# A change to a kernel

A Trainium2 kernel in raw Bass. Each change is traced through the code before it is run; then its result is given, and at the end why.

## The inputs

From the reference program:

~~~python
kernel_name = 'mk_conv_attn_hybrid_d2_conv_nhwc256_r2_672dbb'
~~~

The reference program's inputs, by name, type and shape:

~~~text
x: float32 [4, 32, 32, 128]
L0_conv_v_w: float32 [128, 256]
L0_conv_v_b: float32 [256]
L0_conv_qd_w: float32 [128, 144]
L0_conv_qd_b: float32 [144]
L0_conv_qs_w: float32 [128, 72]
L0_conv_qw_w: float32 [128, 72]
L0_conv_qw_b: float32 [72]
L0_conv_out_w: float32 [256, 128]
L0_conv_out_b: float32 [128]
L0_conv_prior: float32 [1, 1, 1, 1, 9, 2]
L0_conv_dscale: float32 [1, 1, 1, 8, 1, 1]
L1_attn_W_x: float32 [256, 128]
L1_attn_b_x: float32 [256]
L1_attn_W_slice: float32 [32, 32]
L1_attn_b_slice: float32 [32]
L1_attn_W_temp: float32 [1, 32]
L1_attn_b_temp: float32 [1]
L1_attn_W_out: float32 [128, 256]
L1_attn_b_out: float32 [128]
L1_ffn_Wr: float32 [128, 8]
L1_ffn_br: float32 [8]
L1_ffn_ln_g: float32 [8, 128]
L1_ffn_ln_b: float32 [8, 128]
L1_ffn_W1: float32 [8, 128, 512]
L1_ffn_b1: float32 [8, 512]
L1_ffn_W2: float32 [8, 512, 128]
L1_ffn_b2: float32 [8, 128]
~~~

## The kernel

This version passes the check below. Parts that the changes do not touch are left out, as marked.

~~~python
from contextlib import ExitStack
from collections import namedtuple
import concourse.bass as bass
from concourse import mybir
F32 = mybir.dt.float32
I32 = mybir.dt.int32
U32 = mybir.dt.uint32
ALU = mybir.AluOpType
ACT = mybir.ActivationFunctionType
AX = mybir.AxisListType.X
P = 128
B, HH, WW, C = 4, 32, 32, 128
N = HH * WW
NT = N // P
# ... lines 15 to 19 left out
HALF_ROWS = 64
# ... lines 21 to 39 left out
HG, S, DH = 4, 32, 32
LOG_NEG_LOG_EPS = 2.625792
EPS = 1e-5
E, HID = 8, 512
# ... lines 44 to 66 left out
PE_STEPS = {9: ("turn_tn",), 10: ("xpT0",), 11: ("xpT1",), 12: ("temps",), 13: ("xp0",), 15: ("xp1",),
            18: ("logits0",), 19: ("logits1",), 20: ("logits2",), 21: ("logits3",), 23: ("turn_e0",),
            25: ("turn_e1",), 26: ("sums",), 27: ("M",), 28: ("out",), 35: ("turn_xt",), 36: ("router",),
            43: ("ranks",), 44: ("turn_gate",), 45: ("b2",)}
ACT_STEPS = {5: ("std",), 9: ("tnT",), 10: ("xpT0",), 11: ("xpT1",), 18: ("logits0",), 19: ("logits1",),
             20: ("logits2",), 21: ("logits3", "exp0"), 23: ("e0", "exp1"), 25: ("e1",), 27: ("M",),
             31: ("std1",), 35: ("xt",), 36: ("std2",), 38: ("exp",), 44: ("gateT",)}
DVE_STEPS = {3: ("stats",), 6: ("normalise",), 8: ("bout",), 12: ("temps",), 13: ("recip0",), 14: ("xp0",),
             15: ("recip1",), 16: ("xp1",), 18: ("logits0",), 19: ("logits1", "max0"), 20: ("logits2",),
             21: ("logits3", "max1"), 25: ("norms",), 26: ("bdE",), 28: ("add",), 29: ("stats1",),
             32: ("normalise1",), 34: ("stats2",), 36: ("top",), 38: ("normalise2",), 40: ("gates",), 43: ("rows",),
             44: ("columns0",), 45: ("b2",), 46: ("columns1",), 47: ("columns2",)}
# ... lines 79 to 141 left out
def share_of(slot, first, slots, count):
    at = slot - first
    return range(count * at // slots, count * (at + 1) // slots) if 0 <= at < slots else range(0)
def conv_attn_moe(nc, t_in, out):
    x_d = t_in["x"].rearrange("b h w c -> (b h w) c").rearrange("(b t p) c -> b p t c", t=NT, p=P)
    out_d = out.rearrange("b h w c -> (b h w) c").rearrange("(b t p) c -> b p t c", t=NT, p=P)
    with ExitStack() as ctx:
        def sb(name, shape, dt=F32):
            return ctx.enter_context(nc.sbuf_tensor(name, shape, dt))
        def sem(name):
            return ctx.enter_context(nc.semaphore(name))
        s = namedtuple("Events", EVENTS.split())(*[sem(n) for n in EVENTS.split()])
        rows_loaded = (s.rows_even, s.rows_odd)
        values_loaded = (s.values_even, s.values_odd)
        rows_dram = nc.dram_tensor("set_rows", [B, P, G * KINDS * SETS], F32, kind="Internal").ap()
        sorted_dram = nc.dram_tensor("sorted_rows", [ROWS * P, C], F32, kind="Internal").ap()
        expert_dram = nc.dram_tensor("expert_rows", [ROWS * P, C], F32, kind="Internal").ap()
        values_dram = nc.dram_tensor("group_values", [B, G, N, GC], F32, kind="Internal").ap()
        ident = sb("ident", [P, P])
        gn_avg = sb("gn_avg", [P, P])
        head_mask = sb("head_mask", [P, P])
        head_pick = sb("head_pick", [P, P])
        wq = sb("wq", [C, COLS])
        wv = sb("wv", [C, G * GC])
        qbias = sb("qbias", [P, COLS])
        vbias = sb("vbias", [P, G * GC])
        prior_b = sb("prior_b", [P, K, 2])
        dscale_b = sb("dscale_b", [P, G])
        outw = sb("outw", [P, G, C])
        outb_b = sb("outb_b", [P, C])
        boutb_b = sb("boutb_b", [P, C])
        bx_b = sb("bx_b", [P, 256])
        bx_col = sb("bx_col", [P, 2])
        bslice_raw = sb("bslice_raw", [P, 1])
        bslice_col = sb("bslice_col", [P, 1])
        btemp_col = sb("btemp_col", [P, 1])
        wxT = sb("wxT", [C, 256])
        woutT = sb("woutT", [P, 2, C])
        ws_bd = sb("ws_bd", [P, P])
        wt_col = sb("wt_col", [P, 1])
        wt_bd = sb("wt_bd", [P, P])
        wr = sb("wr", [C, E])
        br_b = sb("br_b", [P, E])
        lngT = sb("lngT", [C, E])
# ... lines 186 to 192 stand in the diff
        pos = sb("pos", [P, 2, SET_TILES * K])
        row_i = sb("row_i", [P, 2], I32)
        row_f = sb("row_f", [P, 1])
        pick = sb("pick", [P, NV])
        past = sb("past", [P, NA - 1])
        lane = sb("lane", [P, NA - 2])
        count = sb("count", [P, GRID])
        zeros = sb("zeros", [P, P])
        ones = sb("ones", [P, P])
        earlier = sb("earlier", [P, P])
        before_e = sb("before_e", [P, E, E])
        full_tiles = sb("full_tiles", [P, E])
        x_tok = sb("x_tok", [P, TILES, C])
        rw = sb("rw", [P, 2, KINDS, SETS])
        vd = sb("vd", [P, 2, GRID, GC])
        ysb = sb("ysb", [P, DEPTH, CHUNK, NU, GRID])
        xsb = sb("xsb", [P, DEPTH, CHUNK, NV, GRID])
        asb = sb("asb", [P, GRID, NI, AM])
        osp = sb("osp", [P, 2, NI, NU, NJ * AM])
        REGION = 11776
        region = sb("region", [P, REGION])
        at = [0]
        def part(n):
            at[0] += n
            assert at[0] <= REGION, at[0]
            return region[:, at[0] - n:at[0]]
        xwide = part(N + 8)
        xnorm = xwide[:, 0:N]
        xdiff = part(N)
        v_flat = part(NT * G * GC)
        v_sb = v_flat.rearrange("p (t m) -> p t m", t=NT)
        q_flat = part(4 * QN)[0:SETS, :]
        q_all = q_flat.rearrange("p (q g i a k) -> p q g i a k", q=4, g=G, i=NI, a=NA)
        turn_flat = part(G * KINDS * P)
        turn_in = turn_flat.rearrange("p (g r i n) -> p g r i n", g=G, r=KINDS, i=NI)
        ring_flat = ring[:, :, :, :].rearrange("p r w n -> p (r w n)")
        rowstage = ring_flat[:, 0:G * KINDS * SETS].rearrange("p (g r n) -> p g r n", g=G, r=KINDS)
        row_diff = ring_flat[:, G * KINDS * SETS:G * KINDS * SETS + N]
        stage = picked[:, :, :].rearrange("p m c -> p (m c)")[:, 0:8 * P]
        wx_raw = stage[:, 0:2 * P].rearrange("p (h c) -> p h c", h=2)
        wout_raw = stage[:, 2 * P:4 * P]
        ws_raw = stage[:, 4 * P:5 * P]
        lng = stage[0:E, 5 * P:6 * P]
        lnb = stage[0:E, 6 * P:7 * P]
        b1_raw = stage[0:EJ, 7 * P:8 * P]
        early = asb[:, :, :, :].rearrange("p x i n -> p (x i n)")
        wd_raw = early[:, 0:2 * G * K]
        bd_raw = early[:, 2 * G * K:4 * G * K]
        pos_n = SET_TILES * K
        pos_i = early[:, 4 * G * K:4 * G * K + 2 * pos_n].bitcast(I32).rearrange("p (d n) -> p d n", d=2)
        grid_i = early[:, 4 * G * K + 2 * pos_n:4 * G * K + 2 * pos_n + GRID].bitcast(I32)
        at[0] = 0
        tn_tok = part(NT * C).rearrange("p (t c) -> p t c", t=NT)
        tnT = part(N)
        xpT = part(2 * N).rearrange("p (h n) -> p h n", h=2)
        Slices = namedtuple("Slices", "temp rtemp xp_tok eT e_tok bdE Msb")
        def slices(temp, rtemp, xp_tok, eT, e_tok, bdE, Msb):
            return Slices(temp, rtemp, xp_tok.rearrange("p (t c) -> p t c", t=NT),
                          eT.rearrange("p (h n) -> p h n", h=2), e_tok.rearrange("p (t c) -> p t c", t=NT),
                          bdE.rearrange("p (h n) -> p h n", h=2), Msb.rearrange("p (h n) -> p h n", h=2))
        woven_slices = slices(part(512), part(512), part(NT * 256), part(2 * N), part(NT * 256), part(2 * P), part(2 * P))
        x_flat = xsb[:, :, :, :, :].rearrange("p d s v x -> p (d s v x)")
        y_flat = ysb[:, :, :, :, :].rearrange("p d s u y -> p (d s u y)")
        last_slices = slices(y_flat[:, 0:512], y_flat[:, 512:1024], x_flat[:, 0:2 * N], x_flat[:, 2 * N:4 * N],
                             x_flat[:, 4 * N:6 * N], y_flat[:, 1024:1024 + 2 * P], y_flat[:, 1024 + 2 * P:1024 + 4 * P])
# ... lines 258 to 264 stand in the diff
        row_marks = part(TOP * NT * E).rearrange("p (c t e) -> p c t e", c=TOP, e=E)
        tile_marks = part(E * E).rearrange("p (i e) -> p i e", e=E)
        owner = part(ROWS * E).rearrange("p (i e) -> p i e", e=E)
        owner_col = part(ROWS * HJ * E).rearrange("p (i j e) -> p i j e", j=HJ, e=E)
        assert at[0] <= REGION - ROWS * C - ROWS * P - 2 * HID
        at[0] = REGION - ROWS * C - ROWS * P - 2 * HID
        xsT = part(ROWS * P).rearrange("p (i n) -> p i n", i=ROWS)
        hT = part(2 * HID).rearrange("p (r j n) -> p r j n", r=2, j=HJ)
        rows_in = region[:, REGION - ROWS * C:REGION].rearrange("p (i c) -> p i c", i=ROWS)
        assert at[0] <= REGION - ROWS * C
        last_rows = x_flat[:, 0:ROWS * C].rearrange("p (i c) -> p i c", i=ROWS)
        last_xsT = x_flat[:, ROWS * C:ROWS * (C + P)].rearrange("p (i n) -> p i n", i=ROWS)
        resident = asb[:, :, :, :].rearrange("p x i n -> p (x i n)")[:, 0:E * 2 * HID]\
            .rearrange("p (e w n) -> p e w n", e=E, w=2)
        tail_ring = tuple(buffer.rearrange("p (w n) -> p w n", w=2) for buffer in (
            vd[:, 0, :, :].rearrange("p x c -> p (x c)"), vd[:, 1, :, :].rearrange("p x c -> p (x c)"),
            osp[:, 0, :, :, :].rearrange("p i u n -> p (i u n)")[:, 0:2 * HID],
            osp[:, 1, :, :, :].rearrange("p i u n -> p (i u n)")[:, 0:2 * HID]))
        def rows_of_tile(b, i):
            return rows_in[:, i, :] if b < B - 1 else last_rows[:, i, :]
        def row_chunk(b, q):
            return (rows_in if b < B - 1 else last_rows)[:, CHUNKS[q]:CHUNKS[q + 1], :]
        def turned_rows(b, i):
            return xsT[:, i, :] if b < B - 1 else last_xsT[:, i, :]
        gn_stats = sb("gn_stats", [P, 2, 6])
        gn_mv = sb("gn_mv", [P, 2])
        gn_diff = sb("gn_diff", [P, 1])
        gn_mean = sb("gn_mean", [P, 1])
        gn_spread = sb("gn_spread", [P, 1])
        gn_std = sb("gn_std", [P, 1])
        gn_r = sb("gn_r", [P, 1])
        f_stats = sb("f_stats", [P, NT, 6])
        f_mv = sb("f_mv", [P, NT, 2])
        f_sd = sb("f_sd", [P, NT])
        f_r = sb("f_r", [P, NT])
        norms = sb("norms", [P, NT, 4])
        a_max = sb("a_max", [P, 2])
        a_nmax = sb("a_nmax", [P, 2])
        a_sum = sb("a_sum", [P, 2])
        a_rs = sb("a_rs", [P, 2])
        a_norm = sb("a_norm", [P, 2])
        a_rn = sb("a_rn", [P, 2])
        a_sc = sb("a_sc", [P, 2])
        gate = sb("gate", [P, NT, E])
        gate2 = sb("gate2", [P, NT, E])
        chosen = sb("chosen", [P, TOP, NT, E])
        marks = sb("marks", [P, NT + 1, E])
        by_two = sb("by_two", [P, NT + 2, E])
        by_four = sb("by_four", [P, NT + 4, E])
        tile_count = sb("tile_count", [P, E])
        first_tile = sb("first_tile", [P, E])
        row_f32 = sb("row_f32", [P, TOP * NT])
        row_no = sb("row_no", [P, 2, TOP * NT], U32)
        reached = sb("reached", [P, ROWS, E + 1])
        owner_f = sb("owner_f", [P, ROWS])
        owner_no = sb("owner_no", [P, 2, ROWS], I32)
        scale_col = sb("scale_col", [P, 2, ROWS])
        shift_col = sb("shift_col", [P, 2, ROWS])
        b1_col = sb("b1_col", [P, 2, ROWS, HJ])
        g_w = sb("g_w", [P, 2, TOP, NT])
        rl = sb("rl", [P, NT, E])
        top_v = sb("top_v", [P, NT, 8])
        top_i = sb("top_i", [P, NT, 8], U32)
        top_f = sb("top_f", [P, NT, 2])
        g_d = sb("g_d", [P, NT])
        g_e = sb("g_e", [P, NT])
        g_den = sb("g_den", [P, NT])
        ps = ctx.enter_context(nc.psum_tensor("ps", [P, 8, 512], F32))
        def grid_of(bank):
            return ps[:, bank, 512 - GRID:512]
        def units_of(bank):
            return ps[:, bank + 1, 512 - GRID:512]
        PRODUCT_BANK = (4, 0, 2, 4, 0, 2, 4, 0, 2, 0)
        POSITIONS_MADE, EARLY_CLEAR, TURN_CLEAR, EDGE_CLEAR, ALL_MADE = 9, 10, 13, 14, 22
        def pcol(bank, t):
            return ps[:, bank + t // 4, (t % 4) * P:(t % 4 + 1) * P]
        def two(bank):
            return ps[:, bank:bank + 2, :].rearrange("p a n -> p (a n)")
        def image(b):
            return x_tok[:, b * NT:(b + 1) * NT, :]
        def bank_of(b, use):
            return 6 if b < B - 1 else (4, 2, 0)[use % 3]
        def hidden_bank(b, i):
            return 6 if b < B - 1 else i % 4
        def expert_bank(b, i):
            return 7 if b < B - 1 else 4 + i % 2
        def ring_of(b, i):
            r = i % RING
            return r, b * len(range(r, ROWS, RING)) + i // RING + 1
        def ring_part(b, i, w):
# ... lines 355 to 360 stand in the diff
            return 6 if b else 6 - 2 * h
        def project_bank(ig):
            return 6 if ig < IMAGES_GROUPS - 1 else 4
        def rows_of(ig):
            return rowstage[:, ig, :, :] if ig < 2 else rw[:, ig % 2, :, :]
        def wait_rows(eng, ig):
            if ig < 2:
                eng.wait_ge(s.rows_copied, 1)
            else:
                eng.wait_ge(rows_loaded[ig % 2], 16 * (ig // 2))
        def chunk_of(ch):
            cc = ch % len(CHUNK_SETS)
            return ch // len(CHUNK_SETS), CHUNK_FIRST[cc], CHUNK_SETS[cc]
        def wait_taken(eng, slots):
            eng.wait_ge(s.a_taken, slots - LIFTED[slots])
            if LIFTED[slots]:
                eng.wait_ge(s.a_lifted, LIFTED[slots])
        def first_column(n):
            at = n % GROUP_SLOTS
            return NV * sum(sum(PAIRS, ())[:at]), NV * PAIRS[at // PARTS][at % PARTS]
        def own_wait(eng):
            eng.sem_inc(s.own_wait, 1)
        block = ctx.enter_context(nc.Block())
        loads = {"conv": 0, "rest": 0}
        @block.sync
        def _(sp):
            def load(dst, src, which="rest"):
                loads[which] += 1
                sp.dma_start(dst, src).then_inc(s.weights_loaded if which == "rest" else s.conv_weights_loaded, 16)
            def bc(ap, n, rows=P):
                return ap.rearrange("(o n) -> o n", o=1).broadcast_to([rows, n])
            def load_conv_weights():
                nk = G * K
                load(wd_raw, t_in["L0_conv_qd_w"], "conv")
                load(wq[:, 2 * nk:3 * nk], t_in["L0_conv_qs_w"], "conv")
                load(wq[:, 3 * nk:4 * nk], t_in["L0_conv_qw_w"], "conv")
                load(wv[:, :], t_in["L0_conv_v_w"], "conv")
                load(bd_raw, bc(t_in["L0_conv_qd_b"], 2 * nk), "conv")
                load(prior_b[:, :, :].rearrange("p k d -> p (k d)"),
                     bc(t_in["L0_conv_prior"].rearrange("a b c d k x -> (a b c d k x)"), 2 * K), "conv")
                load(dscale_b[:, :], bc(t_in["L0_conv_dscale"].rearrange("a b c g k x -> (a b c g k x)"), G), "conv")
                load(qbias[:, 3 * nk:4 * nk], bc(t_in["L0_conv_qw_b"], nk), "conv")
                load(outb_b[:, :], bc(t_in["L0_conv_out_b"], C), "conv")
                for j in range(4):
                    load(outw[j * GC:(j + 1) * GC, :, :],
                         t_in["L0_conv_out_w"].rearrange("(g c) o -> c g o", g=G), "conv")
                sp.wait_ge(s.constants_made, EARLY_CLEAR)
                load(vbias[0:1, :], bc(t_in["L0_conv_v_b"], G * GC, 1), "conv")
            def load_other_weights():
                load(wx_raw, t_in["L1_attn_W_x"].rearrange("(h p) c -> p h c", p=P))
                load(wout_raw, t_in["L1_attn_W_out"])
                for h in range(HG):
                    load(ws_raw[h * S:(h + 1) * S, :].rearrange("p (j d) -> p j d", j=HG),
                         t_in["L1_attn_W_slice"].rearrange("g (o d) -> g o d", o=1).broadcast_to([S, HG, DH]))
                load(lng, t_in["L1_ffn_ln_g"])
                load(lnb, t_in["L1_ffn_ln_b"])
                load(b1_raw, t_in["L1_ffn_b1"].rearrange("e (j p) -> (e j) p", p=P))
                load(boutb_b[:, :], bc(t_in["L1_attn_b_out"], C))
                load(bx_b[:, :], bc(t_in["L1_attn_b_x"], 256))
                with nc.allow_non_contiguous_dma(reason="bias columns of a few hundred numbers"):
                    load(bx_col[:, :], t_in["L1_attn_b_x"].rearrange("(h p) -> p h", p=P))
                    for h in range(HG):
                        load(bslice_raw[h * S:(h + 1) * S, :], t_in["L1_attn_b_slice"].rearrange("(p o) -> p o", o=1))
                        load(wt_col[h * S:(h + 1) * S, :], t_in["L1_attn_W_temp"].rearrange("o p -> p o"))
# ... lines 425 to 431 stand in the diff
                  .then_inc(s.rows_zeroed, 16)
            def store_values(b):
                sp.wait_ge(s.columns_biased, COLUMN_STEPS * b + 1)
                sp.wait_ge(s.values_copied, (NT - 1) * (b + 1))
                for g in range(G):
                    sp.dma_start(values_dram[b][g].rearrange("(t p) c -> p t c", p=P),
                                 v_sb[:, :, g * GC:(g + 1) * GC]).then_inc(s.values_stored, 16)
            def store_rows(b):
                sp.wait_ge(s.rows_copied, TURN_STEPS * (b + 1))
                sp.dma_start(rows_dram[b], rowstage.rearrange("p g r n -> p (g r n)")).then_inc(s.rows_stored, 16)
            def load_rows_of(ig):
                b, g = ig // G, ig % G
                if ig == 2 or g == 0:
                    sp.wait_ge(s.rows_stored, 16 * (b + 1))
                if ig >= 4:
                    sp.wait_ge(s.x_away, len(CHUNK_SETS) * (ig - 1))
                    sp.wait_ge(s.y_ready, NU * len(CHUNK_SETS) * (ig - 1))
                sp.dma_start(rw[:, ig % 2, :, :].rearrange("p r n -> p (r n)"),
                             rows_dram[b][:, g * KINDS * SETS:(g + 1) * KINDS * SETS])\
                  .then_inc(rows_loaded[ig % 2], 16)
            def load_values(ig):
                b, g = ig // G, ig % G
                if g == 0:
                    sp.wait_ge(s.values_stored, 16 * G * (b + 1))
                if ig >= 2:
                    sp.wait_ge(s.out_summed, ig - 1)
                for j in range(4):
                    sp.dma_start(vd[j * GRID:(j + 1) * GRID, ig % 2, :, :].rearrange("p x c -> p (x c)"),
                                 values_dram[b][g].rearrange("(y x) c -> y (x c)", x=GRID))\
                      .then_inc(values_loaded[ig % 2], 16)
            def store_image(b):
                sp.wait_ge(s.rows_added, TOP * NT * (b + 1))
                sp.dma_start(out_d[b], image(b)).then_inc(s.image_stored, 16)
            def load_weights(b, i):
                r, fills = ring_of(b, i)
                if i == 0:
                    sp.wait_ge(s.tiles_ready, b + 1)
                if i >= RING:
                    sp.wait_ge(s.expert_summed, ROWS * b + i - RING + 1)
                elif b:
                    sp.wait_ge(s.expert_summed, ROWS * b)
                e = sp.value_load(owner_no[0:1, b % 2, i:i + 1], min_val=0, max_val=E - 1)
                sp.dma_start(ring_part(b, i, 0), t_in["L1_ffn_W1"][bass.ds(e, 1), :, :].rearrange("e d h -> d (e h)"))\
                  .then_inc(ring_loaded[r], 16)
                sp.dma_start(ring_part(b, i, 1).rearrange("p (j d) -> p j d", j=HJ),
                             t_in["L1_ffn_W2"][bass.ds(e, 1), :, :].rearrange("e (j p) d -> p (e j) d", p=P))\
                  .then_inc(ring_loaded[r], 16)
            def load_experts():
                sp.wait_ge(s.out_summed, IMAGES_GROUPS)
                for e in range(E):
                    sp.dma_start(resident[:, e, 0, :], t_in["L1_ffn_W1"][e]).then_inc(s.experts_resident, 16)
                    sp.dma_start(resident[:, e, 1, :].rearrange("p (j d) -> p j d", j=HJ),
                                 t_in["L1_ffn_W2"][e].rearrange("(j p) d -> p j d", p=P))\
# ... lines 485 to 543 left out
        def _(pl):
            pl.memset(ident[:, :], 0.0).then_inc(s.constants_made, 1)
            pl.memset(gn_avg[:, :], 1.0 / GN_GROUP).then_inc(s.constants_made, 1)
            pl.wait_ge(s.constants_made, 2)
            pl.affine_select(out=ident[:, :], in_=ident[:, :], compare_op=ALU.not_equal, fill=1.0, base=0,
# ... lines 549 to 568 left out
            for u in range(NU):
                other = slice((1 - u) * NV * K, (2 - u) * NV * K)
                pl.memset(turn_in[:, :, 2 + u, :, other], 0.0).then_inc(s.constants_made, 1)
            pl.memset(xwide[:, N:N + 8], 0.0).then_inc(s.constants_made, 1)
# ... lines 573 to 653 left out
        def _(pe):
            later_steps = [later for slot in range(SLOTS) for later in prep_steps(PE_PREP, slot)]
            def prepare(b, step):
# ... lines 657 to 662 left out
                if step == 0:
                    pe.wait_ge(s.x_first_loaded if b == 0 else s.x_rest_loaded, 16 if b == 0 else 16 * (B - 1))
                    for t in range(NT):
                        last = pe.transpose(pcol(6, t), x_tok[:, b * NT + t, :], ident[:, :])
# ... lines 667 to 698 left out
                else:
# ... lines 700 to 702 left out
                    for m in range(2 * KINDS):
                        g, r = 2 * h + m // KINDS, m % KINDS
                        last = pe.transpose(ps[:, turn_bank(b, h) + m // KINDS, r * SETS:(r + 1) * SETS],
                                            turn_in[0:SETS, g, r, :, :].rearrange("p i n -> p (i n)"),
                                            ident[0:SETS, 0:SETS])
# ... lines 708 to 713 left out
            def turn_weights():
                pe.wait_ge(s.weights_loaded, 16 * loads["rest"])
                pe.wait_ge(s.group_std, 2)
                for h in range(2):
                    pe.transpose(ps[:, 6, h * P:(h + 1) * P], wx_raw[:, h, :], ident[:, :])
                    last = pe.transpose(ps[:, 6, (2 + h) * P:(3 + h) * P], wout_raw[:, h * P:(h + 1) * P], ident[:, :])
                last.then_inc(s.weights_turned, 1)
                pe.transpose(ps[:, 7, 0:P], ws_raw, ident[:, :])
                pe.transpose(ps[:, 7, P:P + E], lng, ident[0:E, 0:E])
                pe.transpose(ps[:, 7, P + E:P + 2 * E], lnb, ident[0:E, 0:E])
                pe.transpose(ps[:, 7, 2 * P:2 * P + EJ], b1_raw, ident[0:EJ, 0:EJ]).then_inc(s.ffn_turned, 1)
            def products(n):
# ... lines 726 to 729 left out
                for q in range(pairs):
                    for j in range(NJ):
                        col = (before + q) * NJ + j
                        for i in range(NI):
                            rows = slice(HALF_ROWS * i, HALF_ROWS * i + HALF_ROWS)
                            last = pe.matmul(ps[64 * j:64 * j + 64, bank + i, NV * GRID * q:NV * GRID * (q + 1)],
                                             ysb[rows, ch % DEPTH, col, :, :].rearrange("p u y -> p (u y)"),
                                             xsb[rows, ch % DEPTH, col, :, :].rearrange("p v x -> p (v x)"),
# ... lines 738 to 740 left out
            def contract(ig):
# ... lines 742 to 744 left out
                for k in range(xs):
                    for d in range(4):
                        for j in range(4):
                            rows, jc = slice(32 * j, 32 * j + 32), (j + d) % 4
                            x = jc * xs + k
                            last = pe.matmul(ps[32 * jc:32 * jc + 32, j, 0:NI * AM], vd[rows, ig % 2, x, :],
                                             asb[rows, x, :, :].rearrange("p i n -> p (i n)"),
                                             start=(k == 0), stop=(k == xs - 1), skip_group_check=True)
                last.then_inc(s.out_summed, 1)
            def project(ig):
                pe.wait_ge(s.out_copied, 4 * (ig + 1))
                for t in range(NT):
                    last = pe.matmul(pcol(project_bank(ig), t), osp[:, ig % 2, t // 4, t // 2 % 2, t % 2 * P:(t % 2 + 1) * P],
# ... lines 758 to 821 left out
            def attend(b, step):
                woven = b < B - 1
                if step == "turn_tn":
# ... lines 825 to 830 left out
                    for t in range(NT):
                        last = pe.transpose(pcol(bank_of(b, 0), t), tn_tok[:, t, :], ident[:, :])
                    last.then_inc(s.tn_turned, 1)
                elif step in ("xpT0", "xpT1"):
# ... lines 835 to 838 left out
                    for c in range(2):
                        last = pe.matmul(ps[:, bank_of(b, 1 + h) + c, :], wxT[:, h * P:(h + 1) * P],
                                         tnT[:, c * 512:(c + 1) * 512], start=True, stop=True)
                    last.then_inc(s.xpT_summed, 1)
                elif step == "temps":
                    pe.wait_ge(s.xpT_copied, 2 * b + 2)
                    for i in range(4):
                        h, c = i // 2, i % 2
                        last = pe.matmul(ps[32 * i:32 * i + 32, bank_of(b, 3), :],
# ... lines 848 to 850 left out
                elif step in ("xp0", "xp1"):
# ... lines 852 to 857 left out
                    for t in range(4):
                        last = pe.matmul(ps[:, bank_of(b, 4 + half) + t // 2, (t % 2) * 256:(t % 2 + 1) * 256],
# ... lines 860 to 862 left out
                elif step[:-1] == "logits":
# ... lines 864 to 876 left out
                    bank = bank_of(b, 6 + i)
# ... lines 878 to 880 left out
                elif step in ("turn_e0", "turn_e1"):
# ... lines 882 to 888 left out
                    for t in range(NT):
                        last = pe.transpose(pcol(bank_of(b, 10 + h), t), own(b).eT[:, h, t * P:(t + 1) * P], ident[:, :])
                    last.then_inc(s.e_turned, 1)
                elif step == "sums":
                    pe.wait_ge(s.e_copied, 2 * b + 2)
                    for h in range(2):
                        for t in range(NT):
                            last = pe.matmul(ps[:, bank_of(b, 12), h * P:(h + 1) * P], own(b).xp_tok[:, t, h * P:(h + 1) * P],
                                             own(b).e_tok[:, t, h * P:(h + 1) * P], start=(t == 0), stop=(t == NT - 1))
                    last.then_inc(s.slice_sums, 1)
                elif step == "M":
                    pe.wait_ge(s.bdE_done, b + 1)
                    for h in range(2):
                        last = pe.matmul(ps[:, bank_of(b, 13), h * P:(h + 1) * P], own(b).bdE[:, h, :], woutT[:, h, :],
                                         start=True, stop=True)
                    last.then_inc(s.M_summed, 1)
                elif step == "out":
                    pe.wait_ge(s.M_copied, 2 * b + 2)
                    for t in range(NT):
                        for h in range(2):
                            last = pe.matmul(pcol(bank_of(b, 14), t), own(b).eT[:, h, t * P:(t + 1) * P], own(b).Msb[:, h, :],
                                             start=(h == 0), stop=(h == 1))
                    last.then_inc(s.attn_out, 1)
                elif step == "turn_xt":
                    pe.wait_ge(s.en_chain, 4 * b + 3)
                    pe.wait_ge(s.attn_added, b + 1)
                    for t in range(NT):
                        last = pe.transpose(pcol(bank_of(b, 15), t), tn_tok[:, t, :], ident[:, :])
                    last.then_inc(s.xt_turned, 1)
                elif step == "router":
                    pe.wait_ge(s.xt_copied, b + 1)
                    for t in range(NT):
                        last = pe.matmul(ps[:, bank_of(b, 17), t * E:(t + 1) * E], xtT[:, t * P:(t + 1) * P], wr[:, :],
                                         start=True, stop=True)
                    last.then_inc(s.router_summed, 1)
                elif step == "ranks":
                    pe.wait_ge(s.gate_done, b + 1)
                    pe.wait_ge(s.sort_consts, 6)
                    bank = bank_of(b, 16)
                    pe.matmul(ps[:, bank, 0:(NT + 1) * E], ones[:, :], by_two[:, 1:NT + 2, :].rearrange("p t e -> p (t e)"),
                              start=True, stop=False, skip_group_check=True)
                    pe.matmul(ps[:, bank, 0:NT * E], earlier[:, :], marks[:, 1:NT + 1, :].rearrange("p t e -> p (t e)"),
                              start=False, stop=True, skip_group_check=True).then_inc(s.ranks_summed, 1)
                elif step == "turn_gate":
                    if woven:
# ... lines 934 to 948 stand in the diff
                pe.wait_ge(s.b2_added, b + 1)
                if q == 0 and b == B - 1:
                    pe.wait_ge(s.hidden_ready, ROWS * b)
                    pe.wait_ge(s.expert_copied, ROWS * b)
                elif q >= 2:
                    pe.wait_ge(s.tiles_scaled, TURNS * b + q - 1)
                for i in range(4 * q, min(4 * q + 4, ROWS)):
                    last = pe.transpose(ps[:, 6 + q % 2, i % 4 * P:(i % 4 + 1) * P], rows_of_tile(b, i), ident[:, :])
                last.then_inc(s.tiles_turned, 1)
            def hidden(b, i):
                if b < B - 1:
                    r, fills = ring_of(b, i)
                    pe.wait_ge(ring_loaded[r], 32 * fills)
                    pe.wait_ge(s.tiles_scaled, TURNS * (b + 1))
                    if i:
                        pe.wait_ge(s.hidden_ready, ROWS * b + i)
                else:
                    pe.wait_ge(s.tail_weights_copied, i + 1)
                    pe.wait_ge(s.tiles_scaled, TURNS * b + i // 4 + 1)
                    if i >= 4:
                        pe.wait_ge(s.hidden_ready, ROWS * b + i - 3)
                for j in range(HJ):
                    last = pe.matmul(ps[:, hidden_bank(b, i), j * P:(j + 1) * P], ring_part(b, i, 0)[:, j * P:(j + 1) * P],
                                     turned_rows(b, i), start=True, stop=True)
                last.then_inc(s.hidden_summed, 1)
            def finish(b, i):
                pe.wait_ge(s.hidden_ready, ROWS * b + i + 1)
                if b < B - 1:
                    if i:
                        pe.wait_ge(s.expert_copied, ROWS * b + i)
                elif i >= 2:
                    pe.wait_ge(s.expert_copied, ROWS * b + i - 1)
                for j in range(HJ):
                    last = pe.matmul(ps[:, expert_bank(b, i), 0:C], hT[:, i % 2, j, :],
                                     ring_part(b, i, 1)[:, j * P:(j + 1) * P], start=(j == 0), stop=(j == HJ - 1))
                last.then_inc(s.expert_summed, 1)
            def tile(b, i):
                if i < ROWS:
                    hidden(b, i)
                if i:
                    finish(b, i - 1)
            def work(b, slot):
                for step in PE_STEPS.get(slot, ()):
                    attend(b, step)
# ... lines 993 to 1046 left out
        def _(act):
            act.wait_ge(s.small_constants, 1)
            def prepare(b, step):
                if step == 0:
                    act.wait_ge(s.x_transposed, b + 1)
                    act.activation(xnorm, two(6), ACT.Copy).then_inc(s.x_copied, 1)
# ... lines 1053 to 1055 left out
                elif step < COLUMN + NT:
# ... lines 1057 to 1060 left out
                    act.activation(v_sb[:, c, :], ps[:, prep_bank(b, c) + 1, 0:G * GC], ACT.Copy)\
# ... lines 1062 to 1071 left out
                else:
# ... lines 1073 to 1079 left out
                    act.activation(rowstage[:, 2 * h:2 * h + 2, :, :].rearrange("p g r n -> p g (r n)"),
                                   ps[:, bank:bank + 2, 0:KINDS * SETS], ACT.Copy).then_inc(s.rows_copied, 1)
            def turn_weights():
                act.wait_ge(s.weights_turned, 1)
                act.activation(wxT[:, :], ps[:, 6, 0:256], ACT.Copy).then_inc(s.turned_copied, 1)
                act.activation(woutT[:, :, :].rearrange("p h c -> p (h c)"), ps[:, 6, 256:512], ACT.Copy)\
                   .then_inc(s.turned_copied, 1)
                act.wait_ge(s.ffn_turned, 1)
                act.activation(lnbT[:, :], ps[:, 7, P + E:P + 2 * E], ACT.Copy).then_inc(s.ln_cols_copied, 1)
                act.activation(lngT[:, :], ps[:, 7, P:P + E], ACT.Copy).then_inc(s.ln_cols_copied, 1)
                act.activation(ws_bd[:, :], ps[:, 7, 0:P], ACT.Copy).then_inc(s.ln_cols_copied, 1)
                act.activation(b1_turned[:, :], ps[:, 7, 2 * P:2 * P + EJ], ACT.Copy).then_inc(s.ln_cols_copied, 1)
# ... lines 1092 to 1100 left out
            def spread_out(ig):
# ... lines 1102 to 1104 left out
                for m in range(4):
                    j, u = m // 2, m % 2
                    act.activation(osp[:, ig % 2, :, u, :].rearrange("p i (q r) -> p i q r", r=NA)
                                   [:, :, :, NV * j:NV * j + NV],
                                   ps[:, m, 0:NI * AM].rearrange("p (i q v) -> p i q v", i=NI, v=NV),
                                   ACT.Copy).then_inc(s.out_copied, 1)
            def lift(n):
# ... lines 1112 to 1114 left out
                act.activation(asb[:, :, :, first:first + m].rearrange("p x i m -> p i x m"),
                               ps[:, bank:bank + 2, 0:GRID * m].rearrange("p i (m x) -> p i x m", x=GRID),
                               ACT.Copy).then_inc(s.a_lifted, 1)
            def attend(b, step):
                if step == "std":
                    act.wait_ge(s.ln_stats, b + 1)
                    act.activation(f_sd[:, :], f_mv[:, :, 1], ACT.Sqrt, bias=eps_col[:, :]).then_inc(s.ln_std, 1)
                elif step == "tnT":
                    act.wait_ge(s.tn_turned, b + 1)
                    act.activation(tnT, two(bank_of(b, 0)), ACT.Copy).then_inc(s.tnT_copied, 1)
                elif step in ("xpT0", "xpT1"):
                    h = int(step[-1])
                    act.wait_ge(s.xpT_summed, 2 * b + h + 1)
                    act.activation(xpT[:, h, :], two(bank_of(b, 1 + h)), ACT.Identity, bias=bx_col[:, h:h + 1])\
                       .then_inc(s.xpT_copied, 1)
                elif step[:-1] == "logits":
                    i = int(step[-1])
                    h, c = i // 2, i % 2
                    act.wait_ge(s.logits_summed, 4 * b + i + 1)
                    if b and i == 0 and b < B - 1:
                        act.wait_ge(s.expert_stored, 16 * 3 * b)
                    act.activation(own(b).eT[:, h, c * 512:(c + 1) * 512], ps[:, bank_of(b, 6 + i), :], ACT.Identity,
                                   bias=bslice_col[:, :]).then_inc(s.logits_biased, 1)
                elif step in ("exp0", "exp1"):
                    soften(b, int(step[-1]))
                elif step in ("e0", "e1"):
                    h = int(step[-1])
                    act.wait_ge(s.e_turned, 2 * b + h + 1)
                    act.activation(own(b).e_tok[:, :, h * P:(h + 1) * P],
                                   two(bank_of(b, 10 + h)).rearrange("p (t c) -> p t c", t=NT),
                                   ACT.Copy).then_inc(s.e_copied, 1)
                elif step == "M":
                    act.wait_ge(s.M_summed, b + 1)
                    act.wait_ge(s.scale_done, b + 1)
                    for h in range(2):
                        act.activation(own(b).Msb[:, h, :], ps[:, bank_of(b, 13), h * P:(h + 1) * P], ACT.Copy,
                                       scale=a_sc[:, h:h + 1]).then_inc(s.M_copied, 1)
                elif step == "std1":
                    act.wait_ge(s.en_stats1, b + 1)
                    act.activation(f_sd[:, :], norms[:, :, 1], ACT.Sqrt, bias=eps_col[:, :]).then_inc(s.en_std1, 1)
                elif step == "std2":
                    act.wait_ge(s.en_stats2, b + 1)
                    act.activation(f_sd[:, :], norms[:, :, 3], ACT.Sqrt, bias=eps_col[:, :]).then_inc(s.en_std2, 1)
                elif step == "xt":
                    act.wait_ge(s.xt_turned, b + 1)
                    act.activation(xtT, two(bank_of(b, 15)), ACT.Copy).then_inc(s.xt_copied, 1)
                elif step == "exp":
                    act.wait_ge(s.router_chain, (2 * NT + 2) * (b + 1))
                    act.activation(g_e[:, :], g_d[:, :], ACT.Exp).then_inc(s.exp_ready, 1)
# ... lines 1164 to 1170 stand in the diff
                act.activation(own(b).eT[:, h, :], own(b).eT[:, h, :], ACT.Exp, bias=a_nmax[:, h:h + 1],
                               accum_out=a_sum[:, h:h + 1]).then_inc(s.exp_done, 1)
            def gelu(b, i):
                act.wait_ge(s.hidden_summed, ROWS * b + i + 1)
                act.wait_ge(s.columns_ready, b + 1)
                if i >= 2:
                    act.wait_ge(s.expert_summed, ROWS * b + i - 1)
                for j in range(HJ):
                    last = act.activation(hT[:, i % 2, j, :], ps[:, hidden_bank(b, i), j * P:(j + 1) * P], ACT.Gelu,
                                          bias=b1_col[:, b % 2, i, j:j + 1])
                last.then_inc(s.hidden_ready, 1)
            def work(b, slot):
                for step in ACT_STEPS.get(slot, ()):
                    attend(b, step)
                for i in tile_of(b, slot):
                    if i < ROWS:
                        gelu(b, i)
            def side(b, slot):
                if b == 0:
                    for image_no, step in prep_steps(ACT_PREP, slot):
                        prepare(image_no, step)
                    if slot == TURN_SLOT:
                        turn_weights()
                for b_, at in (works(b, slot) if b < B else tail_works(slot)):
                    work(b_, at)
            for _, step in ACT_PREP:
                if step < TURN + 2 or step == SCALE:
                    prepare(0, step)
            act.wait_ge(s.small_constants, 7)
            for ch in range(2):
                x_edges(ch)
                for v in range(NV):
                    x_ramp(ch, v)
                prepare(0, TURN + 2 + ch)
            for n in range(LAST):
                ch, part_no = n // PARTS, n % PARTS
                side(n // SLOTS, n % SLOTS)
                if ch + 2 < ALL_CHUNKS:
                    if part_no == 0:
                        x_edges(ch + 2)
                        x_ramp(ch + 2, 0)
                    else:
                        x_ramp(ch + 2, 1)
                        x_ramp(ch + 2, 2)
# ... lines 1215 to 1222 left out
        def _(dve):
# ... lines 1224 to 1272 left out
            def prepare(b, step):
# ... lines 1274 to 1295 left out
                elif step == 20:
                    dve.tensor_copy(row_diff[:, 0:WW], xnorm[:, 0:WW])
                    chain(s.differenced, dve.tensor_tensor(row_diff[:, WW:N], xnorm[:, WW:N], xnorm[:, 0:N - WW],
# ... lines 1299 to 1305 left out
                elif step == 16:
                    dve.tensor_tensor(image(b), image(b), outb_b[:, :].rearrange("p (o c) -> p o c", o=1)
                                      .broadcast_to([P, NT, C]), ALU.add).then_inc(s.out_bias_added, 1)
# ... lines 1309 to 1356 left out
            def edge_weights(b, d):
# ... lines 1358 to 1362 left out
                for u in range(NU):
                    half = slice(u * NV * K, (u + 1) * NV * K)
# ... lines 1365 to 1412 left out
            def attend(b, step):
# ... lines 1414 to 1434 left out
                elif step == "bout":
                    dve.wait_ge(s.tile_normalised, b + 1)
                    dve.tensor_tensor(img, img, boutb_b[:, :].rearrange("p (o c) -> p o c", o=1)
                                      .broadcast_to([P, NT, C]), ALU.add).then_inc(s.bout_added, 1)
                elif step == "temps":
                    dve.wait_ge(s.temps_summed, b + 1)
                    chain(s.scale_chain, dve.tensor_scalar(own(b).temp, ps[:, bank_of(b, 3), :], btemp_col[:, :], -0.4,
# ... lines 1442 to 1447 left out
                elif step in ("xp0", "xp1"):
                    half = int(step[-1])
                    dve.wait_ge(s.xp_summed, 2 * b + half + 1)
                    dve.tensor_tensor(own(b).xp_tok[:, 4 * half:4 * half + 4, :],
                                      two(bank_of(b, 4 + half)).rearrange("p (t c) -> p t c", t=4),
                                      bx_b[:, :].rearrange("p (o c) -> p o c", o=1).broadcast_to([P, 4, 256]),
                                      ALU.add).then_inc(s.xp_copied, 1)
                elif step[:-1] == "logits":
# ... lines 1456 to 1459 left out
                    dve.tensor_tensor(half, half, ps[:, bank_of(b, 6 + i) + 1, :], ALU.mult).then_inc(s.logits_done, 1)
# ... lines 1461 to 1474 left out
                elif step == "bdE":
                    dve.wait_ge(s.slice_sums, b + 1)
                    dve.tensor_tensor(own(b).bdE, ps[:, bank_of(b, 12), 0:256].rearrange("p (h n) -> p h n", h=2),
                                      head_mask[:, :].rearrange("p (o n) -> p o n", o=1).broadcast_to([P, 2, P]),
                                      ALU.mult).then_inc(s.bdE_done, 1)
                elif step == "add":
                    dve.wait_ge(s.attn_out, b + 1)
                    dve.wait_ge(s.bout_added, b + 1)
                    dve.tensor_tensor(img, img, two(bank_of(b, 14)).rearrange("p (t c) -> p t c", t=NT), ALU.add)\
# ... lines 1484 to 1522 left out
                elif step == "rows":
# ... lines 1524 to 1526 left out
                elif step == "b2":
                    dve.wait_ge(s.b2_summed, b + 1)
                    dve.tensor_tensor(img, img, two(bank_of(b, 19)).rearrange("p (t c) -> p t c", t=NT), ALU.add)\
                       .then_inc(s.b2_added, 1)
            def find_top(b):
                RC = 2 * NT + 2
                dve.wait_ge(s.router_summed, b + 1)
                chain(s.router_chain, dve.tensor_tensor(
                    rl[:, :, :], ps[:, bank_of(b, 17), 0:NT * E].rearrange("p (t e) -> p t e", e=E),
# ... lines 1536 to 1547 left out
            def find_gates(b):
# ... lines 1549 to 1565 left out
                dve.tensor_tensor(gate[:, :, :], chosen[:, 0, :, :], along(g_w[:, b % 2, 0, :], E), ALU.mult)
                chain(s.gate_chain, dve.tensor_tensor(gate2[:, :, :], chosen[:, 1, :, :], along(g_w[:, b % 2, 1, :], E),
                                                      ALU.mult), 8 * b + 8)
                dve.tensor_tensor(gate[:, :, :], gate[:, :, :], gate2[:, :, :], ALU.add).then_inc(s.gate_done, 1)
            def find_rows(b):
                RC = 9
                sums = ps[:, bank_of(b, 16), 0:(NT + 1) * E].rearrange("p (t e) -> p t e", e=E)
# ... lines 1573 to 1625 left out
            def copy_rows(b, i):
                dve.wait_ge(s.expert_summed, ROWS * b + i + 1)
                dve.tensor_copy(rows_of_tile(b, i), ps[:, expert_bank(b, i), 0:C]).then_inc(s.expert_copied, 1)
# ... lines 1629 to 1716 left out
~~~

## The check

Each version is built for the chip and then run in the instruction-level simulator with its race detector on. The run must end, and the outputs must be finite and agree with the reference within bounds. A version can fail by a data race, a semaphore race, a deadlock, NaN or inf, wrong values, a read of memory that it has not written, or a refusal by the build. The simulator fills memory that was never written with NaN and refuses most reads of bytes that still belong to an earlier tile.

## Change 1, to the kernel above

~~~diff
--- before.py
+++ after.py
@@ -186,7 +186,7 @@
         lnbT = sb("lnbT", [C, E])
         b1_turned = sb("b1_turned", [P, EJ])
         ring = sb("ring", [P, RING, 2, HID])
-        b2 = sb("b2", [E, C])
+        b2 = sb("b2", [P, C])
         picked = sb("picked", [P, TOP * NT, C])
         eps_col = sb("eps_col", [P, 1])
         width_col = sb("width_col", [P, 1])
@@ -258,7 +258,7 @@
         def own(b):
             return woven_slices if b < B - 1 else last_slices
         at[0] = 0
-        gateT = part(N)[0:E, :]
+        gateT = part(N)[:, 0:4 * P].rearrange("p (h n) -> p h n", n=P)
         xn_tok = part(NT * C).rearrange("p (t c) -> p t c", t=NT)
         xtT = part(N)
         row_base = part(NT * E).rearrange("p (t e) -> p t e", e=E)
@@ -355,6 +355,9 @@
             return ring[:, i % RING, w, :] if b < B - 1 else tail_ring[i % RING][:, w, :]
         ring_loaded = (s.ring_0, s.ring_1, s.ring_2, s.ring_3)
         tiles_loaded = (s.tiles_loaded_0, s.tiles_loaded_1, s.tiles_loaded_2)
+        def gate_strip(t):
+            j = t // 4
+            return slice(32 * j, 32 * j + E), t % 4
         def prep_bank(b, c):
             return 6 if b else 6 - 2 * (c % 2)
         def turn_bank(b, h):
@@ -425,7 +428,8 @@
                 load(btemp_col[:, :], bc(t_in["L1_attn_b_temp"], 1))
                 load(wr[:, :], t_in["L1_ffn_Wr"])
                 load(br_b[:, :], bc(t_in["L1_ffn_br"], E))
-                load(b2[:, :], t_in["L1_ffn_b2"])
+                for j in range(NT // 4):
+                    load(b2[32 * j:32 * j + E, :], t_in["L1_ffn_b2"])
                 sp.wait_ge(s.sort_consts, 5)
                 sp.dma_start(sorted_dram.rearrange("(i p) c -> p i c", p=P),
                              zeros[:, :].rearrange("p (o c) -> p o c", o=1).broadcast_to([P, ROWS, C]))\
@@ -934,15 +938,15 @@
                         pe.wait_ge(s.slots_ready, b + 1)
                     bank = bank_of(b, 18)
                     for t in range(NT):
-                        last = pe.transpose(ps[0:E, bank + t // 4, (t % 4) * P:(t % 4 + 1) * P], gate[:, t, :],
-                                            ident[:, :])
+                        rows, h = gate_strip(t)
+                        last = pe.matmul(ps[rows, bank, h * P:(h + 1) * P], gate[:, t, :], ident[:, :], start=True, stop=True)
                     last.then_inc(s.gate_turned, 1)
                 elif step == "b2":
                     pe.wait_ge(s.gateT_copied, b + 1)
                     pe.wait_ge(s.slots_ready, b + 1)
-                    for t in range(NT):
-                        last = pe.matmul(pcol(bank_of(b, 19), t), gateT[:, t * P:(t + 1) * P], b2[:, :],
-                                         start=True, stop=True)
+                    for t in (0, 4, 1, 5, 2, 6, 3, 7):
+                        rows, h = gate_strip(t)
+                        last = pe.matmul(pcol(bank_of(b, 19), t), gateT[rows, h, :], b2[rows, :], start=True, stop=True)
                     last.then_inc(s.b2_summed, 1)
             def turn_rows(b, q):
                 pe.wait_ge(tiles_loaded[q // 2], 16 * (b + 1))
@@ -1164,7 +1168,7 @@
                 elif step == "gateT":
                     bank = bank_of(b, 18)
                     act.wait_ge(s.gate_turned, b + 1)
-                    act.activation(gateT, ps[0:E, bank:bank + 2, :].rearrange("p a n -> p (a n)"), ACT.Copy)\
+                    act.activation(gateT, ps[:, bank, 0:4 * P].rearrange("p (h n) -> p h n", n=P), ACT.Copy)\
                        .then_inc(s.gateT_copied, 1)
             def soften(b, h):
                 act.wait_ge(s.max_done, 2 * b + h + 1)
~~~

### Trace

1. The diff, hunk by hunk.
   - `b2` grows from `[E, C]` to `[P, C]`.
   - `gateT` goes from partitions 0:8 × 1024 columns of `region` to 128 partitions × columns 0:512, viewed `[P, 4, 128]`.
   - `gate_strip(t)` is new: t=0..3 gives rows 0:8, t=4..7 gives rows 32:40, and the column block is t % 4.
   - The `b2` load runs twice, at partitions 0 and 32, on `weights_loaded`.
   - `turn_gate`: eight transposes over two PSUM banks become eight matmuls against `ident` into one bank.
   - `b2` step: tile order 0,4,1,5,2,6,3,7, operands taken from the strips.
   - ACT `gateT`: copies all 128 partitions of one bank instead of 8 partitions of two.

2. `b2` space. The allocator reserves bytes on all partitions whatever the partition count, so 512 bytes per partition were taken before and are taken now. No growth.

3. Load count. `for j in range(NT // 4)` has NT = 1024/128 = 8, so j = 0, 1, writing rows 0:8 and 32:40. Each call raises `loads["rest"]` and increments by 16. PE waits `16 * loads["rest"]` in `turn_weights`; the sync body is defined first and the total is taken from the dictionary, so the added 16 is counted. Other waits on this semaphore may lie in omitted lines; none printed holds a literal count. Both copies of b2 are therefore landed before PE passes that wait, well ahead of slot 45.

4. `turn_gate` arithmetic. `pe.matmul(ps[rows, bank, h * P:(h + 1) * P], gate[:, t, :], ident[:, :], ...)` gives `gate[:, t, :].T @ I`, shape 8×128. t=0 goes to rows 0:8, columns 0:128; t=3 to rows 0:8, columns 384:512; t=4 to rows 32:40, columns 0:128; t=7 to rows 32:40, columns 384:512. Each sum has one nonzero term, so the value is gate itself in fp32. Output starts 0 and 32 are legal column tile positions, K=128 starts at row 0.

5. Flags there. Does `start=True` for t=1 spoil t=0? It clears only written-bits of bank × quadrant, not data, and no later matmul accumulates there. t=4 touches quadrant 1 only. Two column tiles in one bank use disjoint partitions under one row tile, which the Trainium skill's PSUM page permits. No loss.

6. ACT now reads partitions 8:32 and 40:128, which the new matmuls do not write. Were those bytes ever written? For b<3, `bank_of(b, 18)` is 6. `prepare(0, 0)` transposes eight full 128×128 tiles into `pcol(6, t)`, filling banks 6 and 7 on all partitions; `turn_xt` refills them each image. For b=3, 18 % 3 = 0 gives bank 4; `turn_tn` with use 0 fills banks 4 and 5, and `turn_xt` with use 15 fills them again. The stale numbers are finite transposed activations or sums, not unwritten memory.

7. Can the wider read race? The latest earlier writers of the bank are PE instructions ahead of the last matmul that increments `gate_turned`; matmuls complete in program order, and ACT waits `b + 1`. Which accesses touch quadrants 1 to 3 of that bank without quadrant 0? `temps` writes rows 32, 64, 96, but at slot 12, far before; products use `PRODUCT_BANK` values 0, 2, 4, hence banks 0..5, against bank 6 here while woven. For b=3 in bank 4, `load_experts` and the tail follow the last contraction, and `project_bank(31)` = 4 is written on full partitions, quadrant 0 included. A full-width access met the old read on quadrant 0 as well. DVE `find_rows` reads bank 6 for woven images, but the woven branch waits `slots_ready`; for b=3 use 16 is bank 2, apart from bank 4.

8. Next writer of the read bank. Woven `b2` writes banks 6 and 7 and first waits `gateT_copied, b + 1`. For b=3, use 19 gives banks 2 and 3; `slots_ready` precedes, so the rank sums in bank 2 have been consumed. The tail's `expert_bank` 4 and 5 comes behind `b2_added` through `turn_rows`.

9. `gateT` in `region`. Columns 0:512 belong also to `xwide` and, through `at[0] = 0`, `tn_tok`. Does writing partitions 8:128 destroy something live? All printed `tn_tok` and `xnorm` accesses in these columns span all partitions. Such an access also covers partitions 0:8, columns 0:512, which the former copy wrote; the hazard at instruction level is the same pair with the same waits, and live data would have been damaged in its first eight partitions. `turn_xt` reads `tn_tok` at slot 35, before `xt_copied`, router and gate. `xn_tok` starts at column 1024, as before. `normalise2` lines are left out, yet any overlap of theirs across partitions falls under the same containment.

10. Copy and read agree. Both sides are `[128, 4, 128]`, so strip rows and block h land unchanged. Step `b2` reads `gateT[rows, h, :]` 8×128 against `b2[rows, :]` 8×128, both starting at 0 or both at 32; matching row positions are legal. The garbage partitions 8:32 and 40:128 are never contracted because K=8.

11. Row tiles. Matmuls for t and t+4 can overlap in the array. Do two row tiles hit one bank? `pcol(bank, t)` uses `bank + t // 4`: t=0..3 go to bank B from row tile 0, t=4..7 to bank B+1 from row tile 32. Each row tile keeps its own bank, so the collision the Trainium skill's PSUM page reports between row tiles does not arise.

12. Row tiles at the edges. `ranks` and `turn_gate` use K=128, occupying every row group. Products with 64-row tiles use other banks while woven. After `b2`, `turn_rows` waits `b2_added`. `b2_summed` sits on t=7, the last issued; in-order completion covers all eight.

13. Weighing. Indices, legality, load count and ordering all hold. The riskiest access is the ACT read and write over partitions the matmuls leave alone; earlier full-bank transposes supply finite bytes, `gate_turned` orders them, and no later matmul uses them. The remaining doubt is in omitted lines and how the builder treats M=8 at partition 32. A pass is forecast.

Verdict before the run: it passes the check (chance of passing: 86 in 100).

### Result

The version passed the check. It also gave the right result on a Trainium2 chip.

## Why change 1 passed

A near version failed with a data race:

~~~text
PsumBankConflict: PSUM bank conflict (core 0): PE WRITE(ps) and the earlier PE WRITE(ps) both use PSUM bank 6, partitions 0-31, and nothing orders them: the earlier instruction is PE instruction #4145 and engine PE is only synchronized with PE instructions through #4124. PSUM collision: two Tensor Engine matmuls from different row tiles (stationary operands at SBUF partitions 0 and 64, tiling mode 32x128) write the same PSUM bank quadrant (partitions 0-127 and 0-127) without ordering. The PE array runs different row tiles of one tiling mode concurrently; on trn2 this is NRT error 1004 (PSUM_COLLISION) at 4 or more fp32 columns per matmul and silently wrong sums at 1-2 columns.
[cut]
~~~

From that version to this one:

~~~diff
--- before.py
+++ after.py
@@ -259,5 +259,5 @@
             return woven_slices if b < B - 1 else last_slices
         at[0] = 0
-        gateT = part(N)[:, 0:NT // 4 * P].rearrange("p (h n) -> p h n", n=P)
+        gateT = part(N)[:, 0:4 * P].rearrange("p (h n) -> p h n", n=P)
         xn_tok = part(NT * C).rearrange("p (t c) -> p t c", t=NT)
         xtT = part(N)
@@ -357,6 +357,6 @@
         tiles_loaded = (s.tiles_loaded_0, s.tiles_loaded_1, s.tiles_loaded_2)
         def gate_strip(t):
-            j = (2 * t + t // 4) % 4
-            return slice(32 * j, 32 * j + E), t % 4 // 2
+            j = t // 4
+            return slice(32 * j, 32 * j + E), t % 4
         def prep_bank(b, c):
             return 6 if b else 6 - 2 * (c % 2)
@@ -429,5 +429,5 @@
                 load(wr[:, :], t_in["L1_ffn_Wr"])
                 load(br_b[:, :], bc(t_in["L1_ffn_br"], E))
-                for j in range(4):
+                for j in range(NT // 4):
                     load(b2[32 * j:32 * j + E, :], t_in["L1_ffn_b2"])
                 sp.wait_ge(s.sort_consts, 5)
@@ -1169,5 +1169,5 @@
                     bank = bank_of(b, 18)
                     act.wait_ge(s.gate_turned, b + 1)
-                    act.activation(gateT, ps[:, bank, 0:NT // 4 * P].rearrange("p (h n) -> p h n", n=P), ACT.Copy)\
+                    act.activation(gateT, ps[:, bank, 0:4 * P].rearrange("p (h n) -> p h n", n=P), ACT.Copy)\
                        .then_inc(s.gateT_copied, 1)
             def soften(b, h):
~~~

The place most easily broken is the `b2` step. Its eight matmuls contract only eight rows, so their stationary operands `gateT[rows, h, :]` sit in narrow row tiles. The message says that different row tiles of one tiling mode run concurrently and must not write the same PSUM bank quadrant without ordering. The PSUM page of the Trainium skill states the same rule.

`j = t // 4` keeps it right. `pcol` picks its bank with `bank + t // 4`, so one quotient chooses both strip and bank. Tiles 0..3 read partitions 0:8 and write the first bank; tiles 4..7 read 32:40 and write the second. The interleaved order `(0, 4, 1, 5, 2, 6, 3, 7)` then alternates banks as well as row tiles.

The near version had `j = (2 * t + t // 4) % 4`, which gives 0, 2, 0, 2 for t = 0..3 and 1, 3, 1, 3 for t = 4..7. Bank 6, the first `b2` bank of a woven image, then received output from row tiles 0 and 64, exactly the partitions in the message. The pair is likely t = 0 and t = 1. Their different columns do not help, because the conflict is per bank and quadrant.

In `turn_gate` all matmuls contract 128 rows, so no second row tile exists there.

The trace in hindsight. The forecast was right. Step 11 decided it: row tile 0 goes only to bank B, row tile 32 only to bank B+1.



Step 8 took it from `slots_ready` that the rank sums were consumed, though the line that increments it is left out. Step 9 argued around the left-out `normalise2` lines by containment, and step 3 could not see every wait on `weights_loaded`. The result settles that the builder accepts eight-partition outputs (M=8) that start at partition 32. It also settles that the wider ACT copy meets no unwritten bytes or race in the simulator. The chip result was right as well.

To carry over. When matmuls with a small contraction are spread over several row strips, tabulate stationary start partition against output bank for every index, and check that no bank quadrant gets unordered writes from two row tiles.
